# A change to a kernel

A Trainium2 kernel in Tile. Each change is traced through the code before it is run; then its result is given, and at the end why.

## The inputs

From the reference program:

~~~python
kernel_name = 'mk_macaron_d1_jaxref_r8_a7ddfe'
_drawn_inputs = setup_inputs
def setup_inputs(seed: int=0):
    np.random.seed(seed)
    _w = jnp.asarray
    def _L0_attn_setup():
        import jax, jax.numpy as jnp
        import numpy as np
        H = 32
        DN = 128
        DR = 64
        DV = 128
        DQ = DN + DR
        HID = 512
        NEG_INF = -1e+30
        key = jax.random.key(seed)
        k0, k1, k2, k3 = jax.random.split(key, 4)
        B, S = (4, 128)
        hidden_states = jax.random.normal(k0, (B, S, HID), dtype=jnp.float32)
        wq = jax.random.normal(k1, (HID, H * DQ), dtype=jnp.float32) * 0.02
        wkv = jax.random.normal(k2, (HID, H * (DN + DV) + DR), dtype=jnp.float32) * 0.02
        wo = jax.random.normal(k3, (H * DV, HID), dtype=jnp.float32) * 0.02
        return {'hidden_states': hidden_states, 'wq': wq, 'wkv': wkv, 'wo': wo}
    _L0_attn_in = _L0_attn_setup()
    def _L0_ffn_setup():
        import jax, jax.numpy as jnp
        import numpy as np
        BATCH, SEQ, D = (2, 256, 512)
        K, TOPK, RANK = (64, 16, 16)
        ALPHA = 32.0
        SCALING = ALPHA / RANK
        key = jax.random.key(seed)
        k1, k2, k3, k4 = jax.random.split(key, 4)
        x = jax.random.normal(k1, (BATCH, SEQ, D), dtype=jnp.float32)
        A = jax.random.normal(k2, (K, RANK, D), dtype=jnp.float32) * 0.02
        B = jax.random.normal(k3, (K, D, RANK), dtype=jnp.float32) * 0.02
        Wr = jax.random.normal(k4, (K, D), dtype=jnp.float32) * 0.02
        return {'x': x, 'A': A, 'B': B, 'Wr': Wr}
    _L0_ffn_in = _L0_ffn_setup()
    _d = {'L0_attn_hidden_states': _L0_attn_in['hidden_states'], 'L0_attn_wq': _L0_attn_in['wq'], 'L0_attn_wkv': _L0_attn_in['wkv'], 'L0_attn_wo': _L0_attn_in['wo'], 'L0_ffn_A': _L0_ffn_in['A'], 'L0_ffn_B': _L0_ffn_in['B'], 'L0_ffn_Wr': _L0_ffn_in['Wr']}
    _x0 = _d['L0_attn_hidden_states']
    _d['L0_attn_hidden_states'] = jax.random.normal(jax.random.fold_in(jax.random.key(seed), 1), (4, 256, 512), dtype=_x0.dtype)
    del _x0
    return _d
def setup_inputs(seed=0):
    import zlib
    import numpy as np
    out = dict(_drawn_inputs(seed))
    spreads = {}
    factors = {'L0_attn_wq': 4.189, 'L0_ffn_A': 2.73, 'L0_ffn_Wr': 2.896}
    for name, (base, spread) in spreads.items():
        noise = np.random.default_rng([zlib.crc32(name.encode()), seed]).standard_normal(out[name].shape)
        drawn = base * np.exp(spread * noise) if base else spread * noise
        out[name] = jnp.asarray(drawn.astype(out[name].dtype))
    for name, factor in factors.items():
        out[name] = (out[name] * factor).astype(out[name].dtype)
    return out
~~~

## The kernel

This version passes the check below.

~~~python
from contextlib import ExitStack
import concourse.bass as bass
import concourse.tile as tile
from concourse import mybir
from concourse._compat import with_exitstack
from concourse.masks import make_identity
F32 = mybir.dt.float32
AF = mybir.ActivationFunctionType
ALU = mybir.AluOpType
AX = mybir.AxisListType
P = 128
B, S, D = 4, 256, 512
N = B * S
NT = N // P
DC = D // P
H, DN, DR, DV = 32, 128, 64, 128
DQ = DN + DR
HG = 2
NG = H // HG
E, R = 64, 16
KR = E * R
KC = KR // P
SCALE = DQ ** -0.5
EPS = 1e-5
MASKED = -1e30
TAKEN = -3e38
@with_exitstack
def macaron_kernel(
    ctx: ExitStack,
    tc: tile.TileContext,
    x_in: bass.AP,
    wq: bass.AP,
    wkv: bass.AP,
    wo: bass.AP,
    a_t: bass.AP,
    b_t: bass.AP,
    wr_t: bass.AP,
    out: bass.AP,
):
    nc = tc.nc
    const = ctx.enter_context(tc.tile_pool(name="const", bufs=1))
    small = ctx.enter_context(tc.tile_pool(name="small", bufs=4))
    xscope = ctx.enter_context(ExitStack())
    xpool = xscope.enter_context(tc.tile_pool(name="xop", bufs=1))
    vpool = xscope.enter_context(tc.tile_pool(name="wv", bufs=1))
    ps_mm = ctx.enter_context(tc.tile_pool(name="ps_mm", bufs=4, space=bass.MemoryType.PSUM))
    ps_s = ctx.enter_context(tc.tile_pool(name="ps_s", bufs=2, space=bass.MemoryType.PSUM))
    ps_t = ctx.enter_context(tc.tile_pool(name="ps_t", bufs=2, space=bass.MemoryType.PSUM))
    x = const.tile([P, NT, D], F32, tag="x", name="x")
    def load_x(ts):
        for t in ts:
            nc.sync.dma_start(x[:, t, :], x_in[t * P : (t + 1) * P, :])
    load_x((0, 1))
    wr_sb = const.tile([P, DC, E], F32, tag="wr", name="wr_sb")
    nc.sync.dma_start(wr_sb, wr_t.rearrange("(c p) e -> p c e", p=P))
    ident = const.tile([P, P], F32, tag="ident", name="ident")
    make_identity(nc, ident)
    eps = const.tile([P, 1], F32, tag="eps", name="eps")
    nc.gpsimd.memset(eps, EPS)
    warm = const.tile([P, 1], F32, tag="warm", name="warm")
    nc.scalar.activation(warm, eps, AF.Sqrt)
    mask = const.tile([P, 3, P], F32, tag="mask", name="mask")
    nc.gpsimd.memset(mask, 0.0)
    for blk in (0, 2):
        nc.gpsimd.affine_select(
            out=mask[:, blk, :],
            in_=mask[:, blk, :],
            compare_op=ALU.is_ge,
            fill=MASKED,
            base=0,
            pattern=[[-1, P]],
            channel_multiplier=1,
        )
    mask_f = mask.rearrange("p b k -> p (b k)")
    def norm_stats(ts, name):
        n = len(ts)
        mv = small.tile([P, n, 2], F32, tag="mv", name=f"mv_{name}")
        for j, t in enumerate(ts):
            st = small.tile([P, nc.vector.BN_STATS_DIM], F32, tag="st", name=f"st_{name}_{t}")
            nc.vector.bn_stats(out=st, in_=x[:, t, :])
            nc.vector.bn_aggr(out=mv[:, j, :], in_=st)
        std = small.tile([P, n], F32, tag="std", name=f"std_{name}")
        nc.scalar.activation(std, mv[:, :, 1], AF.Sqrt, bias=eps)
        rstd = small.tile([P, n], F32, tag="rstd", name=f"rstd_{name}")
        nc.vector.reciprocal(rstd, std)
        return [(mv[:, j, 0:1], rstd[:, j : j + 1]) for j in range(n)]
    def norm_transposed(pool, t, stat, dst, name):
        mean, rstd = stat
        xn = pool.tile([P, D], F32, tag="xn", name=f"xn_{name}_{t}")
        nc.vector.tensor_scalar(xn, x[:, t, :], mean, rstd, ALU.subtract, ALU.mult)
        pt = ps_t.tile([P, DC, P], F32, tag="pt", name=f"ptx_{name}_{t}")
        for c in range(DC):
            nc.tensor.transpose(pt[:, c, :], xn[:, c * P : (c + 1) * P], ident)
        nc.scalar.copy(dst, pt if dst.ndim == 3 else pt.rearrange("p (o c) k -> p o c k", o=2))
    STEPS = (
        ("M1", 0, True, 0),
        ("M2", 2, True, 5),
        ("M6", 0, False, 2),
        ("M5", 1, True, 1),
        ("M7", 0, False, 4),
        ("M3", 1, False, 3),
        ("M4", 0, False, 6),
    )
    def left_sums(eng, s, a11, a12, a21, a22):
        s3 = s[3] if len(s) > 3 else a21
        eng.tensor_tensor(s[0], a21, a22, ALU.add)
        eng.tensor_tensor(s[1], s[0], a11, ALU.subtract)
        eng.tensor_tensor(s[2], a12, s[1], ALU.subtract)
        eng.tensor_tensor(s3, a11, a21, ALU.subtract)
        return {"M1": a11, "M2": a12, "M3": s[2], "M4": a22, "M5": s[0], "M6": s[1], "M7": s3}
    def right_sums(eng, t, b11, b12, b21, b22):
        eng.tensor_tensor(t[1], b22, b12, ALU.subtract)
        eng.tensor_tensor(b12, b12, b11, ALU.subtract)
        eng.tensor_tensor(t[0], b22, b12, ALU.subtract)
        eng.tensor_tensor(t[2], b21, t[0], ALU.subtract)
        return {"M1": b11, "M2": b21, "M3": b22, "M4": t[2], "M5": b12, "M6": t[0], "M7": t[1]}
    def seven(product, read, name):
        banks = {}
        for m, b, first, r in STEPS:
            if first:
                banks[b] = ps_mm.tile([P, 512], F32, tag="mm", name=f"{name}_{b}")
            product(m, banks[b], first)
            read(r, banks[b])
            yield
    def take(steps, n):
        for _ in range(n):
            next(steps, None)
    READS = ((0, 0, 0), (1, 1, 0), (0, 1, 0), (0, 1, 1), (1, 1, 1), (0, 0, 1), (1, 0, 0))
    LAST = (3, 4, 5, 6)
    def load_experts(scope, name, side, eng, between=None):
        pool = scope.enter_context(
            tc.tile_pool(name=f"{name}_w", bufs=1, side=side, reuse_waits="tile")
        )
        a_sb = pool.tile([P, DC, KR], F32, tag="a", name=f"a_{name}")
        a_v = a_t.rearrange("(c p) k -> p c k", p=P)
        at = pool.tile([P, 3, 2, 512], F32, tag="at", name=f"at_{name}")
        b_sb = pool.tile([P, KC, D], F32, tag="b", name=f"b_{name}")
        b_v = b_t.rearrange("(c p) d -> p c d", p=P)
        def a_block(k, n):
            return slice(2 * k, 2 * k + 2), slice(512 * n, 512 * n + 512)
        def b_block(k, n):
            return slice(4 * k, 4 * k + 4), slice(256 * n, 256 * n + 256)
        order = ((0, 0), (0, 1), (1, 1), (1, 0))
        for kn in order:
            c, e = a_block(*kn)
            nc.sync.dma_start(a_sb[:, c, e], a_v[:, c, e])
        if between is not None:
            between()
        for k in range(2):
            c = slice(4 * k, 4 * k + 4)
            nc.sync.dma_start(b_sb[:, c, :], b_v[:, c, :])
        bt = pool.tile([P, 3, 4, 256], F32, tag="bt", name=f"bt_{name}")
        every = [(k, n) for k in range(2) for n in range(2)]
        a_of = [a_sb[(slice(None), *a_block(*kn))] for kn in every]
        b_of = [b_sb[(slice(None), *b_block(*kn))] for kn in every]
        return (
            right_sums(eng, [at[:, i] for i in range(3)], *a_of),
            lambda: right_sums(nc.gpsimd, [bt[:, i] for i in range(3)], *b_of),
        )
    def ffn(name, pairs, a_right, b_sums, after):
        with ExitStack() as scope:
            work = scope.enter_context(
                tc.tile_pool(name=f"{name}_work", bufs=2, side="right", reuse_waits="tile")
            )
            def gates(n, ps):
                sc = work.tile([P, E], F32, tag="sc", name=f"sc_{n}")
                nc.vector.tensor_copy(sc, ps)
                top = work.tile([P, 8], F32, tag="top", name=f"top_{n}")
                nc.vector.max(out=top, in_=sc)
                left = work.tile([P, E], F32, tag="left", name=f"left_{n}")
                nc.vector.match_replace(
                    out=left, in_to_replace=top, in_values=sc, imm_value=TAKEN
                )
                top2 = work.tile([P, 8], F32, tag="top2", name=f"top2_{n}")
                nc.vector.max(out=top2, in_=left)
                left2 = work.tile([P, E], F32, tag="left2", name=f"left2_{n}")
                nc.vector.match_replace(
                    out=left2, in_to_replace=top2, in_values=left, imm_value=TAKEN
                )
                nmax = work.tile([P, 1], F32, tag="nmax", name=f"nmax_{n}")
                nc.vector.tensor_scalar_mul(nmax, top[:, 0:1], -1.0)
                ex = work.tile([P, E], F32, tag="ex", name=f"ex_{n}")
                nc.scalar.activation(ex, sc, AF.Exp, bias=nmax)
                gate = work.tile([P, E], F32, tag="gate", name=f"gate_{n}", bufs=4)
                den = work.tile([P, 1], F32, tag="den", name=f"den_{n}")
                nc.vector.scalar_tensor_tensor(
                    gate, left2, TAKEN, ex, ALU.is_equal, ALU.mult, accum_out=den
                )
                rden = work.tile([P, 1], F32, tag="rden", name=f"rden_{n}")
                nc.vector.reciprocal(rden, den)
                nc.vector.tensor_scalar_mul(gate, gate, rden)
                return gate
            def prepare(pair):
                n = f"{name}_{pair[0]}"
                stats = norm_stats(pair, n)
                xt = work.tile([P, 2, DC, P], F32, tag="fxT", name=f"fxT_{n}")
                for i, t in enumerate(pair):
                    norm_transposed(work, t, stats[i], xt[:, i], name)
                xs = work.tile([P, 4, 2, P], F32, tag="fxs", name=f"fxs_{n}")
                left = left_sums(
                    nc.vector,
                    [xs[:, i] for i in range(4)],
                    xt[:, 0, 0:2],
                    xt[:, 0, 2:4],
                    xt[:, 1, 0:2],
                    xt[:, 1, 2:4],
                )
                gate = []
                for i, t in enumerate(pair):
                    ps = ps_s.tile([P, 512], F32, tag="s", name=f"pr_{name}_{t}")
                    for c in range(DC):
                        nc.tensor.matmul(
                            ps[:, :E],
                            lhsT=xt[:, i, c, :],
                            rhs=wr_sb[:, c, :],
                            start=(c == 0),
                            stop=(c == DC - 1),
                        )
                    gate.append(gates(f"{name}_{t}", ps[:, :E]))
                return left, gate
            def hidden(pair, left, hgs):
                n = f"{name}_{pair[0]}"
                hg = hgs[pair] = work.tile([P, 2, KR], F32, tag="hg", name=f"hg_{n}")
                def product(m, ps, first):
                    for c in range(2):
                        nc.tensor.matmul(
                            ps,
                            lhsT=left[m][:, c, :],
                            rhs=a_right[m][:, c, :],
                            start=first and c == 0,
                            stop=c == 1,
                            skip_group_check=True,
                        )
                def read(r, ps):
                    i, j, adds = READS[r]
                    to = hg[:, i, j * 512 : (j + 1) * 512]
                    if adds:
                        nc.vector.tensor_tensor(to, to, ps, ALU.add)
                    else:
                        nc.scalar.copy(to, ps)
                yield from seven(product, read, f"ph_{n}")
            def gated(hg, gate):
                ek = E // 2
                for j in range(2):
                    for i in range(2):
                        to = hg[:, i, j * 512 : (j + 1) * 512].rearrange("p (e r) -> p e r", r=R)
                        nc.gpsimd.tensor_tensor(
                            to,
                            to,
                            gate[i][:, j * ek : (j + 1) * ek].unsqueeze(2).to_broadcast([P, ek, R]),
                            ALU.mult,
                        )
            def turned(pair, hg):
                n = f"{name}_{pair[0]}"
                hgT = work.tile([P, 2, KC, P], F32, tag="hgT", name=f"hgT_{n}")
                for j in range(2):
                    for i in range(2):
                        pt = ps_t.tile([P, 4, P], F32, tag="pt", name=f"pth_{n}_{i}_{j}")
                        for c in range(4):
                            cc = j * 4 + c
                            nc.tensor.transpose(pt[:, c, :], hg[:, i, cc * P : (cc + 1) * P], ident)
                        nc.scalar.copy(hgT[:, i, j * 4 : j * 4 + 4, :], pt)
                hs = work.tile([P, 3, 4, P], F32, tag="hs", name=f"hs_{n}")
                return left_sums(
                    nc.vector,
                    [hs[:, i] for i in range(3)],
                    hgT[:, 0, 0:4],
                    hgT[:, 0, 4:8],
                    hgT[:, 1, 0:4],
                    hgT[:, 1, 4:8],
                )
            def back(pair, left, b_right):
                n = f"{name}_{pair[0]}"
                def product(m, ps, first):
                    for c in range(4):
                        nc.tensor.matmul(
                            ps[:, 0:256],
                            lhsT=left[m][:, c, :],
                            rhs=b_right[m][:, c, :],
                            start=first and c == 0,
                            stop=c == 3,
                            skip_group_check=True,
                        )
                def read(r, ps):
                    i, j, _ = READS[r]
                    to = x[:, pair[i], j * 256 : (j + 1) * 256]
                    nc.vector.tensor_tensor(to, to, ps[:, 0:256], ALU.add)
                for _ in seven(product, read, f"po_{n}"):
                    pass
            n = len(pairs)
            hgs, ready = {}, {0: prepare(pairs[0])}
            b_right = None
            for u in range(n + 1):
                hid = hidden(pairs[u], ready[u][0], hgs) if u < n else iter(())
                take(hid, 4)
                if u + 1 < n:
                    ready[u + 1] = prepare(pairs[u + 1])
                if b_right is None:
                    b_right = b_sums()
                if u > 1:
                    after(work, pairs[u - 2])
                if u > 0:
                    left = turned(pairs[u - 1], hgs[pairs[u - 1]])
                take(hid, 3)
                if u < n:
                    gated(hgs[pairs[u]], ready[u][1])
                if u > 0:
                    back(pairs[u - 1], left, b_right)
            after(work, pairs[n - 1])
    wq_v = wq.rearrange("(c p) (h e) -> p c h e", p=P, e=DQ)
    wk_v = wkv[:, : H * DN].rearrange("(c p) (h e) -> p c h e", p=P, e=DN)
    wv_v = wkv[:, H * DN : H * (DN + DV)].rearrange("(c p) (h e) -> p c h e", p=P, e=DV)
    wo_v = wo.rearrange("(h p) d -> p h d", p=P)
    OUTER = {"M1": 0, "M2": 1, "M7": 2, "M4": 3, "M5": 4, "M6": 5, "M3": 6}
    INNER = {"M1": 0, "M2": 1, "M4": 3, "M5": 4, "M6": 5, "M3": 6, "M7": 7}
    xop = xpool.tile([P, 7, 8, S], F32, tag="xop", name="xop")
    def inner_sums(lo, hi):
        o = slice(lo, hi)
        left_sums(nc.vector, [xop[:, o, i] for i in range(4, 8)], *(xop[:, o, i] for i in range(4)))
    def norm_pair(work, pair):
        half, a = divmod(pair[0] // 2, 2)
        sl = slice(2 * a, 2 * a + 2)
        for i, (t, st) in enumerate(zip(pair, norm_stats(pair, f"a{pair[0]}"))):
            dst = xop[:, 2 * half : 2 * half + 2, sl, i * P : (i + 1) * P]
            norm_transposed(work, t, st, dst, "a")
        if half:
            left_sums(
                nc.vector, [xop[:, 4 + i, sl] for i in range(3)], *(xop[:, i, sl] for i in range(4))
            )
        elif a:
            inner_sums(0, 2)
    raw, rights, outs = {}, {}, {}
    def load(kind, p):
        if p >= NG:
            return
        pool = opool if kind == "o" else vpool
        w = pool.tile([P, HG, 512], F32, tag="w", name=f"w{kind}_{p}", bufs=2 if kind == "o" else 1)
        if kind == "o":
            nc.sync.dma_start(w, wo_v[:, p * HG : (p + 1) * HG, :])
        else:
            for j in range(HG):
                nc.sync.dma_start(
                    w[:, j, :].rearrange("p (c e) -> p c e", c=DC), wv_v[:, :, p * HG + j]
                )
        raw[kind, p] = w
    def sums_of(kind, p):
        if p >= NG:
            return
        w = raw[kind, p]
        pool = opool if kind == "o" else vpool
        t = pool.tile([P, 3, 256], F32, tag="t", name=f"t{kind}_{p}", bufs=2 if kind == "o" else 1)
        if kind == "o":
            b = [w[:, k, n * 256 : (n + 1) * 256] for k in range(2) for n in range(2)]
        else:
            b = [w[:, n, k * 256 : (k + 1) * 256] for k in range(2) for n in range(2)]
        rights[kind, p] = right_sums(nc.gpsimd, [t[:, i, :] for i in range(3)], *b)
    def load_qk(p, eng):
        if p >= NG:
            return
        w = {
            m: qkpool.tile([P, 7, P], F32, tag="w", name=f"wqk_{p}_{m}")
            for m in ("M1", "M5", "M2", "M6", "M7", "M3", "M4")
        }
        for m, k, n in (("M1", 0, 0), ("M5", 0, 1), ("M2", 1, 0), ("M3", 1, 1)):
            for i, view in enumerate((wq_v, wk_v)):
                nc.sync.dma_start(
                    w[m][:, i : i + 3 : 2], view[:, 2 * k : 2 * k + 2, p * HG + n, 0:DN]
                )
        right_sums(
            eng, [w[m][:, 0:4] for m in ("M6", "M7", "M4")],
            *(w[m][:, 0:4] for m in ("M1", "M5", "M2", "M3")),
        )
        rights["qk", p] = {
            m: right_sums(eng, [t[:, i] for i in range(4, 7)], *(t[:, i] for i in range(4)))
            for m, t in w.items()
        }
    load("v", 0)
    sums_of("v", 0)
    with ExitStack() as scope:
        experts = load_experts(
            scope, "f1", "right", nc.vector, lambda: load_x(range(2, NT))
        )
        ffn("f1", [(t, t + 1) for t in range(0, NT, 2)], *experts, after=norm_pair)
    attention = ExitStack()
    qkpool = attention.enter_context(
        tc.tile_pool(name="wqk", bufs=8, side="right", reuse_waits="tile")
    )
    work = attention.enter_context(tc.tile_pool(name="work", bufs=2, side="right"))
    hold = attention.enter_context(tc.tile_pool(name="hold", bufs=2, side="right"))
    opool = attention.enter_context(tc.tile_pool(name="wo", bufs=2, side="right"))
    pairs = attention.enter_context(tc.tile_pool(name="pairs", bufs=2, side="right"))
    qks, vs, attns = {}, {}, {}
    BLOCK = ((0, 3), (1, 2))
    def make_qk(p):
        if p >= NG:
            return
        right = rights["qk", p]
        dst = qks[p] = pairs.tile([P, 4, 2, 512], F32, tag="qk", name=f"qk_{p}")
        def part(blocks, r):
            i, j, _ = READS[r]
            return dst[:, blocks, j, i * S : (i + 1) * S]
        def stage(ms, read, name):
            def product(n, ps, first):
                for i, m in enumerate(ms):
                    nc.tensor.matmul(
                        ps[:, i * S : (i + 1) * S],
                        lhsT=right[m][n],
                        rhs=xop[:, OUTER[m], INNER[n]],
                        start=first and i == 0,
                        stop=True,
                        skip_group_check=True,
                    )
            def read_all(r, ps):
                read(r, ps[:, 0 : len(ms) * S].rearrange("p (m s) -> p m s", s=S))
            yield from seven(product, read_all, f"pqk_{p}_{name}")
        def fresh(r, ps):
            to = part(slice(1, 3), r)
            if READS[r][2]:
                nc.vector.tensor_tensor(to, to, ps, ALU.add)
            else:
                nc.scalar.copy(to, ps)
        def branch(r, ps):
            to = part(slice(0, 2), r)
            of = to if READS[r][2] else part(slice(1, 2), r).to_broadcast([P, 2, S])
            nc.vector.tensor_tensor(to, of, ps, ALU.add)
            done(r, 3, 1, 2)
        def onto(blocks):
            def read(r, ps):
                to = part(blocks, r)
                nc.vector.tensor_tensor(to, to, ps, ALU.add)
                if len(range(*blocks.indices(4))) == 2:
                    done(r, 2, 1, 2)
            return read
        def done(r, to, a, b):
            if r in LAST:
                to, a, b = (part(slice(k, k + 1), r) for k in (to, a, b))
                nc.gpsimd.tensor_tensor(to, a, b, ALU.add)
        yield from stage(("M1", "M5"), fresh, "a")
        yield from stage(("M2", "M6"), branch, "b")
        if p > 0:
            sums_of("v", p)
        yield from stage(("M7", "M3"), onto(slice(1, 4, 2)), "c")
        yield from stage(("M4",), onto(slice(1, 2)), "d")
        load_qk(p + 1, nc.gpsimd)
    def make_v(p):
        if p >= NG:
            return
        right = rights["v", p]
        dst = vs[p] = pairs.tile([P, NT, HG, DV], F32, tag="v", name=f"v_{p}")
        def product(m, ps, first):
            for t in range(4):
                for c in range(2):
                    nc.tensor.matmul(
                        ps[:, t * P : (t + 1) * P],
                        lhsT=xop[:, OUTER[m], t // 2 * 2 + c, t % 2 * P : (t % 2 + 1) * P],
                        rhs=right[m][:, c * P : (c + 1) * P],
                        start=first and t == 0 and c == 0,
                        stop=c == 1,
                        skip_group_check=True,
                    )
        def read(r, ps):
            i, j, adds = READS[r]
            to = dst[:, i * 4 : (i + 1) * 4, j, :]
            of = ps.rearrange("p (t e) -> p t e", t=4)
            if adds:
                nc.vector.tensor_tensor(to, to, of, ALU.add)
            else:
                nc.scalar.copy(to, of)
        yield from seven(product, read, f"pv_{p}")
        load("v", p + 1)
    def out_sums(p, eng):
        a = attns[p]
        s = hold.tile([P, 3, 512], F32, tag="so", name=f"so_{p}", bufs=1)
        lefts = left_sums(
            eng,
            [s[:, i, :] for i in range(3)],
            a[:, 0, 0:512],
            a[:, 1, 0:512],
            a[:, 0, 512:1024],
            a[:, 1, 512:1024],
        )
        sums_of("o", p)
        outs[p] = lefts
    def project(p, u):
        lefts, right = outs[p], rights["o", p]
        def product(m, ps, first):
            for tt in range(2):
                nc.tensor.matmul(
                    ps[:, tt * 256 : (tt + 1) * 256],
                    lhsT=lefts[m][:, (2 * u + tt) * P : (2 * u + tt + 1) * P],
                    rhs=right[m],
                    start=first and tt == 0,
                    stop=True,
                    skip_group_check=True,
                )
        def read(r, ps):
            i, j, _ = READS[r]
            to = x[:, i * 4 + 2 * u : i * 4 + 2 * u + 2, j * 256 : (j + 1) * 256]
            nc.vector.tensor_tensor(to, to, ps.rearrange("p (t d) -> p t d", t=2), ALU.add)
        yield from seven(product, read, f"po_{p}_{u}")
    def probs(h, b):
        n = f"{h}_{b}"
        p, j = divmod(h, HG)
        half, a = divmod(b, 2)
        qT, kT = (qks[p][:, BLOCK[half][j], i, a * S : (a + 1) * S] for i in range(2))
        ps = ps_s.tile([P, 512], F32, tag="s", name=f"ps_{n}")
        nc.tensor.matmul(ps[:, 0:P], lhsT=qT[:, 0:P], rhs=kT[:, 0:P], start=True, stop=True)
        nc.tensor.matmul(ps[:, P : 3 * P], lhsT=qT[:, P : 2 * P], rhs=kT, start=True, stop=True)
        s = work.tile([P, 3 * P], F32, tag="s", name=f"s_{n}", bufs=3)
        least = small.tile([P, 2], F32, tag="least", name=f"least_{n}")
        den = small.tile([P, 2], F32, tag="aden", name=f"aden_{n}")
        rden = small.tile([P, 2], F32, tag="arden", name=f"arden_{n}")
        parts = (slice(0, P), slice(P, 3 * P))
        for i, cols in enumerate(parts):
            nc.vector.tensor_tensor_reduce(
                out=s[:, cols],
                in0=ps[:, cols],
                in1=mask_f[:, cols],
                scale=-SCALE,
                scalar=-TAKEN,
                op0=ALU.add,
                op1=ALU.min,
                accum_out=least[:, i : i + 1],
            )
        for i, cols in enumerate(parts):
            nc.scalar.activation(
                s[:, cols],
                s[:, cols],
                AF.Exp,
                bias=least[:, i : i + 1],
                scale=-1.0,
                accum_out=den[:, i : i + 1],
            )
        nc.vector.reciprocal(rden, den)
        for i, cols in enumerate(parts):
            nc.scalar.mul(s[:, cols], s[:, cols], rden[:, i : i + 1])
        return s
    def attend(h, b, pr):
        n = f"{h}_{b}"
        p, j = divmod(h, HG)
        if p not in attns:
            attns[p] = hold.tile([P, HG, N], F32, tag="attn", name=f"attn_{p}")
        pt = ps_t.tile([P, 4, P], F32, tag="pt", name=f"ptp_{n}")
        for blk in range(3):
            nc.tensor.transpose(pt[:, blk, :], pr[:, blk * P : (blk + 1) * P], ident)
        pT = work.tile([P, 3 * P], F32, tag="pT", name=f"pT_{n}")
        nc.vector.tensor_copy(pT, pt[:, 0:3, :].rearrange("p b k -> p (b k)"))
        po = ps_t.tile([P, 512], F32, tag="pt", name=f"pa_{n}")
        nc.tensor.matmul(
            po[:, 0 : 2 * P],
            lhsT=vs[p][:, 2 * b, j, :],
            rhs=pT[:, 0 : 2 * P],
            start=True,
            stop=False,
        )
        nc.tensor.matmul(
            po[:, P : 2 * P],
            lhsT=vs[p][:, 2 * b + 1, j, :],
            rhs=pT[:, 2 * P : 3 * P],
            start=False,
            stop=True,
        )
        nc.scalar.copy(attns[p][:, j, b * S : (b + 1) * S], po[:, 0:S])
    def chain(*parts):
        for part in parts:
            yield from part
    load_qk(0, nc.vector)
    inner_sums(4, 6)
    inner_sums(2, 4)
    inner_sums(6, 7)
    first_qk, first_v = make_qk(0), make_v(0)
    take(first_v, 3)
    for _ in range(4):
        take(first_qk, 6)
        take(first_v, 1)
    for _ in chain(first_qk, first_v):
        pass
    SHARES = (5, 5, 6, 6, 6, 2, 2, 3)
    pending = []
    projecting = iter(())
    for p in range(NG):
        load("o", p)
        making = chain(make_qk(p + 1), make_v(p + 1))
        for j in range(HG):
            h = p * HG + j
            for b in range(B):
                unit = j * B + b
                pending.append((h, b, probs(h, b)))
                share = SHARES[unit]
                for k in range(share):
                    take(making, 1)
                    if unit > 0 and k in (share // 3, share - 1):
                        take(projecting, 1)
                if len(pending) > 1:
                    attend(*pending.pop(0))
                if unit == 0 and p == NG - 1:
                    xscope.close()
                    experts = load_experts(ctx, "f2", "left", nc.gpsimd)
                if unit == 0 and p > 0:
                    out_sums(p - 1, nc.gpsimd)
                    projecting = chain(*(project(p - 1, u) for u in range(2)))
        for _ in making:
            pass
    attend(*pending.pop(0))
    for _ in projecting:
        pass
    out_sums(NG - 1, nc.vector)
    for u in range(2):
        for _ in project(NG - 1, u):
            pass
    attention.close()
    def store(_, pair):
        for t in pair:
            nc.sync.dma_start(out[t * P : (t + 1) * P, :], x[:, t, :])
    ffn("f2", [(t, t + 4) for t in range(4)], *experts, after=store)
def kernel(
    L0_attn_hidden_states,
    L0_attn_wq,
    L0_attn_wkv,
    L0_attn_wo,
    L0_ffn_A,
    L0_ffn_B,
    L0_ffn_Wr,
):
    import numpy as np
    import concourse.bacc as bacc
    from concourse.bass_utils import run_bass_kernel_spmd
    given = {
        "x": np.asarray(L0_attn_hidden_states).reshape(N, D),
        "wq": np.asarray(L0_attn_wq),
        "wkv": np.asarray(L0_attn_wkv),
        "wo": np.asarray(L0_attn_wo),
        "a_t": np.asarray(L0_ffn_A).reshape(KR, D).T,
        "b_t": np.asarray(L0_ffn_B).transpose(0, 2, 1).reshape(KR, D),
        "wr_t": np.asarray(L0_ffn_Wr).T,
    }
    nc = bacc.Bacc("TRN2", target_bir_lowering=False, num_devices=1)
    arrays, args = {}, []
    for name, a in given.items():
        a = np.ascontiguousarray(a)
        arrays[f"in_{name}"] = a
        args.append(
            nc.dram_tensor(f"in_{name}", a.shape, mybir.dt.from_np(a.dtype), kind="ExternalInput").ap()
        )
    args.append(nc.dram_tensor("out_x", (N, D), F32, kind="ExternalOutput").ap())
    with tile.TileContext(nc) as tc:
        macaron_kernel(tc, *args)
    r = run_bass_kernel_spmd(nc, [arrays], core_ids=[0])
    return r.results[0]["out_x"].reshape(B, S, D)
~~~

## The check

Each version is built for the chip and then run in the instruction-level simulator with its race detector on. The run must end, and the outputs must be finite and agree with the reference within bounds. A version can fail by a data race, a semaphore race, a deadlock, NaN or inf, wrong values, a read of memory that it has not written, or a refusal by the build. The simulator fills memory that was never written with NaN and refuses most reads of bytes that still belong to an earlier tile. Tile gives a tile its slot at its first write; tiles of one tag take their slots in the order in which the code first writes them, while other ready work may be reordered; a deadlock over slots is found when the kernel is built.

## Change 1, to the kernel above

~~~diff
--- before.py
+++ after.py
@@ -43,8 +43,8 @@
     xscope = ctx.enter_context(ExitStack())
     xpool = xscope.enter_context(tc.tile_pool(name="xop", bufs=1))
     vpool = xscope.enter_context(tc.tile_pool(name="wv", bufs=1))
-    ps_mm = ctx.enter_context(tc.tile_pool(name="ps_mm", bufs=4, space=bass.MemoryType.PSUM))
-    ps_s = ctx.enter_context(tc.tile_pool(name="ps_s", bufs=2, space=bass.MemoryType.PSUM))
+    ps_mm = ctx.enter_context(tc.tile_pool(name="ps_mm", bufs=5, space=bass.MemoryType.PSUM))
+    ps_s = ctx.enter_context(tc.tile_pool(name="ps_s", bufs=1, space=bass.MemoryType.PSUM))
     ps_t = ctx.enter_context(tc.tile_pool(name="ps_t", bufs=2, space=bass.MemoryType.PSUM))
     x = const.tile([P, NT, D], F32, tag="x", name="x")
     def load_x(ts):
@@ -207,7 +207,7 @@
                 )
                 gate = []
                 for i, t in enumerate(pair):
-                    ps = ps_s.tile([P, 512], F32, tag="s", name=f"pr_{name}_{t}")
+                    ps = ps_mm.tile([P, 512], F32, tag="mm", name=f"pr_{name}_{t}")
                     for c in range(DC):
                         nc.tensor.matmul(
                             ps[:, :E],
@@ -391,6 +391,9 @@
     pairs = attention.enter_context(tc.tile_pool(name="pairs", bufs=2, side="right"))
     qks, vs, attns = {}, {}, {}
     BLOCK = ((0, 3), (1, 2))
+    def chain(*parts):
+        for part in parts:
+            yield from part
     def make_qk(p):
         if p >= NG:
             return
@@ -437,11 +440,10 @@
                 nc.gpsimd.tensor_tensor(to, a, b, ALU.add)
         yield from stage(("M1", "M5"), fresh, "a")
         yield from stage(("M2", "M6"), branch, "b")
-        if p > 0:
-            sums_of("v", p)
         yield from stage(("M7", "M3"), onto(slice(1, 4, 2)), "c")
+        sums_of("v", p + 1)
+        load_qk(p + 1, nc.gpsimd)
         yield from stage(("M4",), onto(slice(1, 2)), "d")
-        load_qk(p + 1, nc.gpsimd)
     def make_v(p):
         if p >= NG:
             return
@@ -466,8 +468,10 @@
                 nc.vector.tensor_tensor(to, to, of, ALU.add)
             else:
                 nc.scalar.copy(to, of)
-        yield from seven(product, read, f"pv_{p}")
-        load("v", p + 1)
+        for i, _ in enumerate(seven(product, read, f"pv_{p}")):
+            if i == 6:
+                load("v", p + 1)
+            yield
     def out_sums(p, eng):
         a = attns[p]
         s = hold.tile([P, 3, 512], F32, tag="so", name=f"so_{p}", bufs=1)
@@ -479,15 +483,14 @@
             a[:, 0, 512:1024],
             a[:, 1, 512:1024],
         )
-        sums_of("o", p)
         outs[p] = lefts
     def project(p, u):
-        lefts, right = outs[p], rights["o", p]
+        right = rights["o", p]
         def product(m, ps, first):
             for tt in range(2):
                 nc.tensor.matmul(
                     ps[:, tt * 256 : (tt + 1) * 256],
-                    lhsT=lefts[m][:, (2 * u + tt) * P : (2 * u + tt + 1) * P],
+                    lhsT=outs[p][m][:, (2 * u + tt) * P : (2 * u + tt + 1) * P],
                     rhs=right[m],
                     start=first and tt == 0,
                     stop=True,
@@ -544,7 +547,8 @@
         for blk in range(3):
             nc.tensor.transpose(pt[:, blk, :], pr[:, blk * P : (blk + 1) * P], ident)
         pT = work.tile([P, 3 * P], F32, tag="pT", name=f"pT_{n}")
-        nc.vector.tensor_copy(pT, pt[:, 0:3, :].rearrange("p b k -> p (b k)"))
+        nc.scalar.copy(pT, pt[:, 0:3, :].rearrange("p b k -> p (b k)"))
+        yield
         po = ps_t.tile([P, 512], F32, tag="pt", name=f"pa_{n}")
         nc.tensor.matmul(
             po[:, 0 : 2 * P],
@@ -561,53 +565,60 @@
             stop=True,
         )
         nc.scalar.copy(attns[p][:, j, b * S : (b + 1) * S], po[:, 0:S])
-    def chain(*parts):
-        for part in parts:
-            yield from part
-    load_qk(0, nc.vector)
+    load_qk(0, nc.gpsimd)
     inner_sums(4, 6)
     inner_sums(2, 4)
     inner_sums(6, 7)
     first_qk, first_v = make_qk(0), make_v(0)
-    take(first_v, 3)
-    for _ in range(4):
-        take(first_qk, 6)
+    take(first_v, 5)
+    for n in (5, 5, 30):
+        take(first_qk, n)
         take(first_v, 1)
-    for _ in chain(first_qk, first_v):
-        pass
-    SHARES = (5, 5, 6, 6, 6, 2, 2, 3)
-    pending = []
-    projecting = iter(())
+    UNITS = (
+        "vvbvv",
+        "vvbv",
+        "qoqbqoq",
+        "qoqbqoq",
+        "qoqbqoq",
+        "qoqbqoqoq",
+        "qoqbqoqoq",
+        "qoqqbqoqq",
+    )
+    LAST_UNITS = ("", "b", "oob", "oob", "oob", "oob", "ooob", "ooob")
+    attending = []
+    nothing = iter(())
     for p in range(NG):
         load("o", p)
-        making = chain(make_qk(p + 1), make_v(p + 1))
-        for j in range(HG):
+        last = p == NG - 1
+        streams = {"q": make_qk(p + 1), "v": make_v(p + 1), "o": nothing}
+        for unit in range(HG * B):
+            j, b = divmod(unit, B)
             h = p * HG + j
-            for b in range(B):
-                unit = j * B + b
-                pending.append((h, b, probs(h, b)))
-                share = SHARES[unit]
-                for k in range(share):
-                    take(making, 1)
-                    if unit > 0 and k in (share // 3, share - 1):
-                        take(projecting, 1)
-                if len(pending) > 1:
-                    attend(*pending.pop(0))
-                if unit == 0 and p == NG - 1:
-                    xscope.close()
-                    experts = load_experts(ctx, "f2", "left", nc.gpsimd)
-                if unit == 0 and p > 0:
-                    out_sums(p - 1, nc.gpsimd)
-                    projecting = chain(*(project(p - 1, u) for u in range(2)))
-        for _ in making:
-            pass
-    attend(*pending.pop(0))
-    for _ in projecting:
-        pass
+            streams["b"] = nothing
+            if len(attending) > last:
+                streams["b"] = attending.pop(0)
+                take(streams["b"], 1)
+            attending.append(attend(h, b, probs(h, b)))
+            for k in (LAST_UNITS if last else UNITS)[unit]:
+                take(streams[k], 1)
+            if unit == last and p > 0:
+                out_sums(p - 1, nc.gpsimd)
+                streams["o"] = chain(*(project(p - 1, u) for u in range(2)))
+            if unit == 0 and last:
+                xscope.close()
+                experts = load_experts(ctx, "f2", "left", nc.gpsimd)
+        for k in "qvo":
+            take(streams[k], 100)
+        sums_of("o", p)
+    projecting = [project(NG - 1, u) for u in range(2)]
+    outs[NG - 1] = {m: attns[NG - 1][:, j, 0:512] for j, m in enumerate(("M1", "M2"))}
+    take(attending[0], 2)
+    take(projecting[0], 2)
+    take(attending[1], 2)
+    take(projecting[1], 2)
     out_sums(NG - 1, nc.vector)
-    for u in range(2):
-        for _ in project(NG - 1, u):
-            pass
+    for steps in projecting:
+        take(steps, 7)
     attention.close()
     def store(_, pair):
         for t in pair:
~~~

### Trace

1. Hunks in order.
- PSUM pools: `ps_mm` 4→5 banks, `ps_s` 2→1.
- Router scores `ps` move to `ps_mm`, tag "mm".
- `chain` moves up.
- `make_qk`: `sums_of("v", p + 1)` and `load_qk(p + 1, ...)` now follow stage "c"; tags "t" of `vpool` (bufs 1), "w" of `qkpool` (bufs 8).
- `make_v`: `load("v", p + 1)` at `i == 6`, before the last yield; tag "w" of `vpool` (bufs 1).
- `out_sums` drops `sums_of("o", p)`.
- `project` reads `outs[p][m]` at each product.
- `attend`: ScalarE copy into `pT`, becomes a generator.
- New prologue, unit schedule and tail.

2. Banks: 5 + 1 + 2 = 8, each tile 512 fp32. `nc.scalar.copy(pT, pt...)` reads PSUM and writes SBUF on ScalarE, which is legal. With one "s" slot, each `probs` score tile waits for the two `tensor_tensor_reduce` reads of the previous one, all written earlier in code.

3. Router tile on "mm". At `take(hid, 4)` in `ffn`, steps M1, M2, M6, M5 have allocated banks 0, 2, 1; bank 2 is finished, banks 0 and 1 stay open. `prepare` adds two tiles, each released after `tensor_copy(sc, ps)`. Two open plus at most two more fit in 5.

4. Prologue. `take(first_v, 5)` runs V steps 0..4. Then q 5, v step 5, q 5, v step 6, where `i == 6` issues `load("v", 1)`; then q 30 runs the remaining 18 steps. `sums_of("v", 1)` after step 21 finds `raw["v", 1]`. The new `w` and `t` tiles wait only on V0 matmuls, all earlier. Open "mm" banks: two of V plus two of the current QK stage, one slot spare.

5. Main loop, group p. `UNITS` holds 4 + 3 = 7 "v"; "q": 4+4+4+5+5+6 = 28; "o": 2+2+2+3+3+2 = 14. These match 7, 4·7 and 2·7. `make_v(p + 1)` runs in units 0 and 1 with `rights["v", p + 1]`, made in `make_qk(p)`; `load("v", p + 2)` falls in unit 1, `sums_of("v", p + 2)` in unit 6 (q steps 18..22). For p + 2 = 16 both return early. `sums_of("o", p)` ends group p, before `project(p, u)` first runs in group p + 1.

6. Slots of `pairs` and `hold` (bufs 2). Is `v_{p+1}` written while `v_{p-1}` is needed? The last reader of `v_{p-1}` is the attend of unit 7 of group p−1, finished at "b" in unit 0 of group p−1+1. Sequence at unit 0 of group p: "vvbvv". The first "v" read is `READS[0]`, `nc.scalar.copy` into `v_{p+1}`, which needs the slot of `v_{p-1}`; the final reader of `v_{p-1}` is the pair of matmuls at "b", written two steps later.

7. Is that a cycle? Traced order at unit 0: first half of attend(p−1, unit 7), `probs`, V step M1 (matmuls into bank 0, copy r=0 into `v_{p+1}`), V step M2 (bank 2, r=5 add into `v_{p+1}`), then "b". The "b" matmuls read `vs[p-1]` and `pT`, write `po` on "pt" (two slots: `pt` just read, the earlier `po` already copied). None of this depends on the V steps by data. The copy gets its slot only after release of `v_{p-1}`; meanwhile Tile may reorder other ready work, so the "b" matmuls and the copy into `attns` can go ahead. `v_{p+1}` is first written after `v_p`, so tag order holds. M2 opens a fresh bank and needs nothing from M1's read. The passing schedule never had this inversion on "v" with `share`: there V came last. The cycle does not close by data or slot: "mm" is not needed by "b".

8. `attn` tag, bufs 2: `attn_p` is first written at "b" in unit 1; it needs `attn_{p-2}` released, read by `project(p - 2)` finished in group p−1. `qk_{p+1}` is first written in unit 2; `qk_{p-1}` was last read by `probs` in group p−1. `out_sums(p - 1)` at the end of unit 0 follows the "b" that writes the last quarter of `attn_{p-1}`. `left_sums` has three scratch tiles there, so `s3` overwrites `a21` = `a[:, 0, 512:1024]` after its writer.

9. `qkpool`: 7 tiles a group in 8 slots. `load_qk(p + 1)` now precedes stage "d", which reads tile M4 of group p. Six old tiles have all readers earlier; one slot is free; so 1 + 6 = 7 slots serve the new tiles while old M4 stays live. The count is exact.

10. Last group, `last` True equals 1. Entering unit 0, `attending` holds one item (group 14, unit 7); `1 > 1` is false, so nothing pops; length becomes 2; string "". Unit 1 pops group 14 unit 7, "b" completes it, then `unit == last` calls `out_sums(14)`. Units 2..7 pop group 15 units 0..5; "o" count 2·4 + 3·2 = 14. Two remain: (h=31, b=2) and (h=31, b=3). Tag "s" of `work` has bufs 3: the pop's transposes precede the new `probs`, so at most two are live when it is written. `xscope.close()` at unit 0: all readers of `xop` and `wv` were traced in group 14.

11. Tail. `outs[15]` gets M1 = `attns[15][:, 0, 0:512]`, M2 = `[:, 1, 0:512]`, equal to `a11`, `a12`; batches 0 and 1 of both heads are written (units 0, 1, 4, 5). `take(attending[0], 2)` runs both halves. `take(projecting[0], 2)` runs M1 (bank 0) and M2 (bank 2); likewise u=1. `rights["o", 15]` exists. Then `out_sums(15)` follows all four quarters and replaces `outs[15]`; remaining steps M6, M5, M7, M3, M4 read it. Banks: bank 0 of u=1 stays open while u=0 uses two; three of five. The tag "so" (bufs 1) is released by `project(14)`. Adds into `x` commute per block.

12. Accumulation bits. Each open bank is its own tile; interleaved streams use different banks, so no `start=True` clears another group's bits, the hazard the Trainium skill, "PSUM — Partial Sum Buffer", describes. Reads of a partial bank between matmuls are synchronised by Tile.

13. "mm" peak in units 2..7: q and o each hold two open banks, plus one passing bank 2 or next-stage bank: every new allocation follows, in code, the last read of a finished bank, so 5 suffice. In unit 0, if V's copy is held (step 7), V holds up to three banks while "b" needs none; later q and o tiles wait and then proceed.

14. Weighing. No wrong operand, stale name or missing writer was found; all counts match. The riskiest access is the first write of `v_{p+1}` ahead of the last read of `v_{p-1}` in "vvbvv"; it closes because the "b" matmuls depend on `vs[p-1]` and on `pT` from `nc.scalar.copy(pT, ...)`, both written earlier, and on a free "pt" slot, not on the V steps. A slot deadlock at build is the remaining possibility. The version is forecast to pass.

Verdict before the run: it passes the check (chance of passing: 70 in 100).

### Result

The version passed the check. It also gave the right result on a Trainium2 chip.

## Why change 1 passed

A near version read memory that it had not written, or went out of bounds:

~~~text
RuntimeError: Attempt to read data for sbuf tensor attn_15_8314 (id: 1022) accessed memory that's potentially conflicting with
  - attn_13_7430 (line 545, id: 914)
~~~

From that version to this one:

~~~diff
--- before.py
+++ after.py
@@ -486,10 +486,10 @@
         outs[p] = lefts
     def project(p, u):
-        lefts, right = outs[p], rights["o", p]
+        right = rights["o", p]
         def product(m, ps, first):
             for tt in range(2):
                 nc.tensor.matmul(
                     ps[:, tt * 256 : (tt + 1) * 256],
-                    lhsT=lefts[m][:, (2 * u + tt) * P : (2 * u + tt + 1) * P],
+                    lhsT=outs[p][m][:, (2 * u + tt) * P : (2 * u + tt + 1) * P],
                     rhs=right[m],
                     start=first and tt == 0,
@@ -612,10 +612,12 @@
         sums_of("o", p)
     projecting = [project(NG - 1, u) for u in range(2)]
+    outs[NG - 1] = {m: attns[NG - 1][:, j, 0:512] for j, m in enumerate(("M1", "M2"))}
+    take(attending[0], 2)
+    take(projecting[0], 2)
+    take(attending[1], 2)
+    take(projecting[1], 2)
     out_sums(NG - 1, nc.vector)
-    for steps in attending:
-        take(steps, 2)
-    for n in (2, 7):
-        for steps in projecting:
-            take(steps, n)
+    for steps in projecting:
+        take(steps, 7)
     attention.close()
     def store(_, pair):
~~~

The tightest place is the tail, where the last group's attention is still pending. With `len(attending) > last`, the last group pops one unit late, so two `attend` generators remain after the loop: head 31, batches 2 and 3. They write `attns[15][:, 1, 512:768]` and `[:, 1, 768:1024]`, together `a[:, 1, 512:1024]`, the `a22` that `left_sums` reads first in `tensor_tensor(s[0], a21, a22, ALU.add)`.

The deciding rule comes from the code: a generator emits instructions only when stepped, and Tile orders a read only after writes traced before it. Here `take(attending[0], 2)` and `take(attending[1], 2)` stand before `out_sums(NG - 1, nc.vector)`. In the near version `out_sums` came before `for steps in attending`, so `a22` was read unwritten. With two "attn" slots, group 15 takes the slot of group 13, which matches the message: a read of `attn_15_8314` conflicting with `attn_13_7430`. The reading instruction is not named; it is likely that first add.

The early `take(projecting[...], 2)` steps, M1 and M2, read only columns 0:512, already written. The later steps find the sums because `lhsT=outs[p][m]` is looked up at each product; a binding fixed at the first step would lack M6 (not run).

The trace in hindsight. Step 11 decided it: it placed `out_sums(15)` after both remaining attends and saw `outs[15]` replaced before M6. Step 10 supplied the count of two pending units.

Step 7 says "V came last" in the passing schedule: true of the order in `making`, correct. Step 6 writes "group p−1+1", which is group p, correct. Step 13 says "every new allocation follows, in code, the last read of a finished bank"; this holds for the reuse of slots. Its count is only loose: bank 2 is read out at M2 before bank 1 opens at M5, and a new stage opens after both banks of the old one are read, so a stream has at most two banks open and q and o together at most four of the 5 in code order. Step 7 says M2 "needs nothing from M1's read": true of its matmuls, false of its read, since `READS[5]` is `(0, 0, 1)` and adds onto the block that `READS[0]` copied. That add waits for the copy, but "b" does not depend on it. Step 8 says the "b" of unit 0 writes "the last quarter" of `attn_{p-1}`; it writes one eighth, `[:, 1, 768:1024]`, the second half of `a22`.

Step 7 rested on Tile reordering ready work; step 14 ranked it riskiest. The build and both runs settle that "vvbvv" gives no slot deadlock.

To carry over. When instruction emission moves into generators that are stepped later, count which generators are still pending at the tail and check that each is stepped to its write before any code that reads the columns it writes is traced.
